# A change to a kernel

A Trainium2 kernel in raw Bass. Each change is traced through the code before it is run; then its result is given, and at the end why.

## The inputs

From the reference program:

~~~python
kernel_name = 'mk_flamingo_gated_d2_seqx_r8_3856e9'
~~~

The reference program's inputs, by name, type and shape:

~~~text
x: float32 [4, 256, 256]
ctx_512: float32 [4, 256, 64]
mask_SxS2_bk1: bool [256, 256]
mask_BxS2_bf0: bool [4, 256]
g_xattn: float32 [2]
g_ffn: float32 [2]
L0_xattn_Wq: float32 [64, 64]
L0_xattn_bq: float32 [64]
L0_xattn_Wk: float32 [64, 64]
L0_xattn_bk: float32 [64]
L0_ffn_router_w: float32 [8, 256]
L0_ffn_shared_gate: float32 [176, 256]
L0_ffn_shared_up: float32 [176, 256]
L0_ffn_shared_down: float32 [256, 176]
L0_ffn_w_gate: float32 [8, 176, 256]
L0_ffn_w_up: float32 [8, 176, 256]
L0_ffn_w_down: float32 [8, 256, 176]
L1_xattn_Wq: float32 [2048, 256]
L1_xattn_w_kc_q: float32 [16, 128, 192]
L1_xattn_w_kc_kv: float32 [16, 128, 64]
L1_xattn_W_qr: float32 [16, 192, 64]
L1_xattn_W_kr: float32 [16, 64, 64]
L1_xattn_Wo: float32 [256, 2048]
L1_ffn_Wr: float32 [256, 8]
L1_ffn_Wg: float32 [8, 256, 256]
L1_ffn_Wu: float32 [8, 256, 256]
L1_ffn_Wd: float32 [8, 256, 256]
~~~

## The kernel

This version passes the check below. Parts that the changes do not touch are left out, as marked.

~~~python
from contextlib import ExitStack
import numpy as np
import concourse.bass as bass
from concourse import mybir
ALU = mybir.AluOpType
ACT = mybir.ActivationFunctionType
F32 = mybir.dt.float32
F32R = mybir.dt.float32r
BF16 = mybir.dt.bfloat16
U8 = mybir.dt.uint8
U32 = mybir.dt.uint32
I32 = mybir.dt.int32
AX = mybir.AxisListType
P = 128
B, S, H = 4, 256, 256
T = S // P
HC = H // P
DC = 64
NE = 8
I0 = 176
J0 = NE * I0 // P
NH = 16
NP = NH // 2
KD, CQ, R = 128, 192, 64
# ... lines 25 to 36 left out
def take(stage, n=1):
    while n != 0:
        if next(stage, "over") == "over":
            assert n is None
            return
        n = n and n - 1
def spread(a, n, b, m):
    for _, s in sorted([((i + 0.5) / n, 0) for i in range(n)] + [((i + 0.5) / m, 1) for i in range(m)]):
# ... lines 45 to 68 stand in the diff
            take(before)
# ... lines 70 to 93 left out
    before, a, heads, w, p, t = a, attn1(B - 1), [ffn1_head(b) for b in range(B)], weights(), plan(), tiles()
# ... lines 95 to 119 left out
    for _ in range(3):
# ... lines 121 to 132 left out
def expert_pieces():
    out = []
    for e in range(NE):
        lo, hi = e * I0, (e + 1) * I0
# ... lines 137 to 140 left out
def flamingo(nc, d, out):
    ctx = ExitStack()
    with ctx:
        def sb(name, shape, dt=F32):
            return ctx.enter_context(nc.sbuf_tensor(name, shape, dt))
        def sem(name):
            return ctx.enter_context(nc.semaphore(name))
        ident = sb("ident", [P, P])
        ident_b = sb("ident_b", [P, P], BF16)
        sel = sb("sel", [P, NH * P], F32R)
# ... lines 151 to 156 left out
        bq0 = sb("bq0", [DC, 1])
        bk0 = sb("bk0", [DC, 1])
        SG = 2 * I0 + NE
        wr1 = sb("wr1", [P, HC, NE])
# ... lines 161 to 167 stand in the diff
        veps = sb("veps", [P, B, T])
# ... lines 169 to 175 stand in the diff
        lgm = sb("lgm", [P, T, NE])
# ... lines 177 to 185 left out
        kv = sb("kv", [P, B * T, DC + 1])
        Kh = sb("Kh", [P, B * S], F32R)
        Kl = sb("Kl", [P, B * S], F32R)
        negm = sb("negm", [P, T, NH])
        negmT = sb("negmT", [P, S], F32R)
        f_d = sb("fold_d", [P, T * H])
# ... lines 192 to 194 left out
        cx = f3A[:, 0:512].rearrange("p (n c) -> p n c", n=B * T)
        cos = f3A[:, 512:640].rearrange("p (t c) -> p t c", t=T)
        sin = f3A[:, 640:768].rearrange("p (t c) -> p t c", t=T)
        accs = f3A[:, 768:1280]
# ... lines 199 to 204 left out
        first = sb("first", [P, 2, NE])
# ... lines 206 to 219 left out
        ranked = sb("ranked", [P, NS * T, 2, NE])
# ... lines 221 to 234 stand in the diff
        NXIN = 4
# ... lines 236 to 238 left out
        def passing(name, shape, dt=F32):
            return layer1.enter_context(nc.sbuf_tensor(name, shape, dt))
# ... lines 241 to 244 left out
        Mq = passing("Mq", [P, 2, HC, NH * DC], F32R)
        w_sgu = passing("w_sgu", [P, HC, SG])
        w_sd = passing("w_sd", [P, 2, H])
        NW, ND = HC * NE * I0, len(PIECES) * H
        late = passing("late", [P, 2 * NW + ND], BF16)
        wg0, wu0 = (late[:, n * NW:(n + 1) * NW].rearrange("p (c n) -> p c n", c=HC) for n in range(2))
        wd0 = late[:, 2 * NW:].rearrange("p (n h) -> p n h", h=H)
        late32 = late[:, :].bitcast(F32)
        mask_add = late32[:, NW:NW + 2048].rearrange("p (n t s) -> p n t s", n=B, t=T)
# ... lines 254 to 263 left out
        cxT = early[0:DC, 0:1024]
        qkT = early[0:DC, 1024:2048].rearrange("p (n a s) -> p n a s", n=2, a=2)
        mask_u8 = early[:, 2048:2048 + 384].bitcast(U8)
        mask_s = mask_u8[:, 0:512].rearrange("p (t s) -> p t s", t=T)
        mask_k = mask_u8[:, 512:1536].rearrange("p (b s) -> p b s", b=B)
# ... lines 269 to 280 stand in the diff
        gv = sb("gv", [P, 2, H])
# ... lines 282 to 296 left out
        bank = [ctx.enter_context(nc.psum_tensor(f"bank{i}", [P, 512], F32)) for i in range(8)]
        def rows(bk):
# ... lines 299 to 306 stand in the diff
        ld_ga = [sem(f"ld_ga_{n}") for n in range(NGA)]
        zeroed = sem("zeroed")
        stored_a = sem("stored_a")
        scattered = sem("scattered")
        y_out = [sem(f"y_out_{n}") for n in range(2)]
        stored = sem("stored")
        S_ = {}
        for n in ("neg_half_set mask_f mask_sum var_eps rstd_ready "
                  "rope_step kT_ready k_hi k_split stats_done fx_ready f0_ready f2_ready f3_ready zero_set perm_set qk_sb qk_ready s0_ready "
# ... lines 316 to 322 stand in the diff
            S_[n] = sem(n)
        cnt = {}
        def done(ins, name, k=1):
            cnt[name] = cnt.get(name, 0) + k
            ins.then_inc(S_[name], k)
        def own(eng, name):
            eng.wait_ge(S_[name], cnt[name])
        def loaded(eng, *names):
            for n in names:
                eng.wait_ge(ld[n], n_ld[n])
        block = ctx.enter_context(nc.Block())
        def load(eng, dst, src, name):
            n_ld[name] += 16
            eng.dma_start(dst, src).then_inc(ld[name], 16)
        FILLS0 = J0 + NE
        def wait_fill0(pe, b, i):
            n = b * FILLS0 + i - 2
            if n >= 0:
                pb, k = divmod(n, FILLS0)
                if k < J0:
                    pe.wait_ge(S_["gu_sb"], pb * J0 + k + 1)
                else:
                    pe.wait_ge(S_["de_sb"], pb * NE + k - J0 + 1)
# ... lines 346 to 377 left out
        def ctx_left(eng, n):
# ... lines 379 to 384 stand in the diff
            return bank[i % 2]
# ... lines 386 to 393 left out
        def w1_free(eng, e):
            if e < 5:
                eng.wait_ge(S_["w_used"], 8 * B)
# ... lines 397 to 407 left out
        def _(sp):
# ... lines 409 to 414 left out
            for b in range(B):
# ... lines 416 to 442 stand in the diff
            load(sp, starts[:], d["starts"], "sort")
            load(sp, first[:], d["first"], "sort")
            sp.wait_ge(S_["zero_set"], 1)
            sp.dma_start(xs.rearrange("(n p) h -> p n h", p=P), zero[:, None, :].to_broadcast([P, SORTED, H])).then_inc(zeroed, 16)
# ... lines 447 to 482 left out
        def _(pool):
# ... lines 484 to 486 left out
            load(pool, mask_k.rearrange("p b k -> p (b k)"), d["mask_k"].to_broadcast([P, B * S]), "mask")
            done(pool.memset(neg_half[:], -0.5), "neg_half_set")
# ... lines 489 to 494 stand in the diff
            done(pool.tensor_scalar(veps[:], mv[:, :, :, 1], EPS, None, ALU.add), "var_eps")
            own(pool, "var_eps")
            done(pool.tensor_tensor(rstd[:].rearrange("p b t -> p (b t)"), veps[:].rearrange("p b t -> p (b t)"),
                                    neg_half[:], ALU.pow), "rstd_ready")
# ... lines 499 to 506 stand in the diff
                own(pool, "rstd_ready")
                done(pool.tensor_scalar(veps[:, b], mv[:, b, :, 1], EPS, None, ALU.add), "var_eps")
# ... lines 509 to 525 left out
            def gather():
                for par in range(2):
                    pool.wait_ge(y_out[par], 16 * ((SORTED + 1 - par) // 2))
# ... lines 529 to 539 left out
            def store(b):
                pool.wait_ge(S_["acc_ready"], 2 * T * (b + 1))
# ... lines 542 to 547 stand in the diff
                cv, rv, kvv = (w.rearrange("p (b t) c -> p b t c", b=B) for w in (cx, rot, kv[:]))
                done(pool.memset(kv[:, :, DC:DC + 1], 1.0), "rope_step")
                done(pool.tensor_tensor(rv[:, :, :, 0:h2], cv[:, :, :, h2:DC], tab(sin, 0, h2), ALU.mult), "rope_step")
                done(pool.tensor_tensor(rv[:, :, :, h2:DC], cv[:, :, :, 0:h2], tab(sin, h2, h2), ALU.mult), "rope_step")
# ... lines 552 to 562 stand in the diff
                if b:
                    own(pool, "cT_lo")
                own(pool, "rstd_ready")
                for n in range(4):
                    pool.wait_ge(S_["q_full"], 4 * b + n + 1)
                    for par in range(2):
# ... lines 569 to 571 left out
                        lo = slice(DC * (1 - par), DC * (1 - par) + DC)
# ... lines 573 to 579 left out
            for n, b in enumerate(LN_ORDER):
                if n in X2 and b:
# ... lines 582 to 595 stand in the diff
                    done(pool.tensor_copy(perm_c[:], xin[:, 0].rearrange("p (a s) -> p a s", a=2)), "perm_set")
# ... lines 597 to 610 left out
                if n == B - 2:
                    pool.wait_ge(S_["s0_masked"], 2 * B)
# ... lines 613 to 615 left out
        def _(act):
            def attn0():
# ... lines 618 to 621 left out
                for b in range(B):
                    act.wait_ge(S_["max0"], b + 1)
# ... lines 624 to 642 stand in the diff
                done(act.activation(flat(fT[:, 0]), bank[0][:], ACT.Copy), "fT0_sb")
# ... lines 644 to 651 left out
                done(act.activation(el[:], lgm[:], ACT.Exp), "router_exp")
                yield
# ... lines 654 to 659 stand in the diff
                if b == 0:
# ... lines 661 to 663 left out
                if b >= 1:
                    act.wait_ge(S_["he_ready"], J0 * b)
                for j in range(J0):
                    act.wait_ge(S_["gu_ready"], b * J0 + j + 1)
# ... lines 668 to 674 left out
                for n in range(8):
                    m = 8 * b + n
                    act.wait_ge(S_["d_ready"], m + 1)
                    if m >= 2:
                        act.wait_ge(S_["cde_ready"], 2 * (m - 1))
# ... lines 680 to 684 left out
            def keys():
                yield
# ... lines 687 to 726 stand in the diff
                act.wait_ge(S_["fT2_ready"], b + 1)
# ... lines 728 to 731 left out
                for n in range(4):
# ... lines 733 to 735 left out
                    for par in range(2):
                        half = slice(DC * par, DC * par + DC)
                        done(act.activation(flat(Qs[half, par, 2 * n:2 * n + 2]), bank1(b, FILL_Q + n)[half, :], ACT.Copy), "q_hi")
                    if b < B - 1:
                        done(act.activation(wait_full(act, b, n), bank1(b, FILL_Q + n)[:], ACT.Copy), "q_full")
# ... lines 741 to 743 left out
                act.wait_ge(S_["mT_ready"], b + 1)
# ... lines 745 to 751 stand in the diff
                        act.wait_ge(S_["sT_ready"], n + 1)
# ... lines 753 to 755 left out
                    if h >= 7 and (h - 7) % 4 == 0:
# ... lines 757 to 761 left out
                        if b < B - 1:
                            done(act.activation(wait_full(act, b, 4 + k), bank_c(b)[:], ACT.Copy), "cT_full")
# ... lines 764 to 767 left out
            def ffn1_head(b):
# ... lines 769 to 772 left out
                else:
                    act.wait_ge(S_["w_used"], 8 * B)
# ... lines 775 to 826 left out
        def _(pe):
            def transpose_f(bk, rows_f, ready):
                for c in range(HC):
                    for t in range(T):
                        ins = pe.transpose(bk[:, c * S + t * P:c * S + (t + 1) * P], rows_f[:, t, c * P:(c + 1) * P], ident[:])
                done(ins, ready)
# ... lines 833 to 842 stand in the diff
                    if b + 1 < B:
                        project(b + 1)
                    pe.wait_ge(S_["qk_sb"], 2 * (b + 1))
# ... lines 846 to 852 stand in the diff
                yield
            def ffn0(b):
                yield
# ... lines 856 to 862 stand in the diff
                        ctx_left(pe, 4 * (b - 1) - 1)
                transpose_f(bank[0], f[:, 0], "fT0_ready")
                yield
# ... lines 866 to 872 stand in the diff
# ... lines 873 to 883 left out
                for t in range(T):
                    ins = pe.transpose(bank[0][0:I0 - P, S + t * P:S + (t + 1) * P], hs[:, t, P:I0], ident[:])
                done(ins, "hsT_ready")
# ... lines 887 to 896 stand in the diff
# ... lines 897 to 899 left out
                def weigh(n):
# ... lines 901 to 905 left out
                    pe.wait_ge(S_["cde_ready"], 2 * (m + 1))
# ... lines 907 to 911 left out
                pe.wait_ge(S_["act_const"], 4)
                pe.wait_ge(S_["hsT_sb"], 2 * (b + 1))
                pe.wait_ge(S_["he_ready"], J0 * (b + 1))
                for n in range(8):
                    t, q = n // 4, n % 4
                    bk = wait_fill0(pe, b, J0 + n)
# ... lines 918 to 930 left out
# ... lines 931 to 983 stand in the diff
            def output(b, t, pr):
                if (t, pr) == (0, 0):
                    pe.wait_ge(S_["cT_lo"], 4 * (b + 1))
                    pe.wait_ge(S_["ctx_ready"], NP * (b + 1))
# ... lines 988 to 992 left out
            def attn1(b):
                kb = slice(b * S, (b + 1) * S)
# ... lines 995 to 1003 stand in the diff
                pe.wait_ge(S_["f2_lo"], b + 1)
                for n in range(4):
                    bk = wait_fill1(pe, b, FILL_Q + n)
                    for j in range(2):
                        pr = 2 * n + j
# ... lines 1009 to 1014 left out
                for h in range(NH):
                    par, pr = h % 2, h // 2
                    bk = wait_fill1(pe, b, FILL_S + h)
                    pe.wait_ge(S_["q_split"], 8 * b + 2 * (pr // 2 + 1))
# ... lines 1019 to 1027 left out
                if b:
                    pe.wait_ge(S_["ctx_ready"], NP * b)
# ... lines 1030 to 1033 left out
                def scores_T(h):
                    par, pr = h % 2, h // 2
# ... lines 1036 to 1062 left out
                def turn_ctx(k):
                    pe.wait_ge(S_["ctx_ready"], NP * b + 2 * k + 2)
# ... lines 1065 to 1072 left out
                    for j in range(2):
                        for t in range(T):
                            pr = 2 * k + j
# ... lines 1076 to 1092 left out
            def ffn1_head(b):
# ... lines 1094 to 1101 left out
                else:
                    pe.wait_ge(S_["ctx_ready"], NP * B)
# ... lines 1104 to 1133 left out
            def tiles():
                more = []
                def turn_x(i):
# ... lines 1137 to 1139 left out
                    elif i == 1:
                        pe.wait_ge(S_["de_sb"], NE * B)
# ... lines 1142 to 1146 left out
                def read_table():
                    pe.wait_ge(S_["table_ready"], 1)
                    _, vs = nc.values_load_multi_w_load_instructions(
# ... lines 1150 to 1162 left out
                def gate_up(i):
# ... lines 1164 to 1168 left out
                    if i == 0:
                        pe.wait_ge(S_["de_sb"], NE * B)
                    elif i == 1:
                        pe.wait_ge(S_["y_sum"], B)
# ... lines 1173 to 1215 left out
        def _(dve):
# ... lines 1217 to 1225 left out
            def ln_apply(b, rows_f, sig):
                for t in range(T):
                    done(dve.tensor_scalar(rows_f[:, t], x[:, b, t], mv[:, b, t, 0:1], rstd[:, b, t:t + 1],
                                           ALU.subtract, ALU.mult), sig)
# ... lines 1230 to 1236 left out
            def attn0():
                def qk(b):
# ... lines 1239 to 1260 stand in the diff
                    dve.wait_ge(S_["act_const"], 1)
                    done(dve.reciprocal(small[:, k, 2], small[:, k, 1]), "attn0_step")
# ... lines 1263 to 1348 left out
            def ffn0(b):
# ... lines 1350 to 1355 left out
                if b:
                    dve.wait_ge(S_["gu_ready"], J0 * b)
# ... lines 1358 to 1371 left out
                for j in range(J0):
                    dve.wait_ge(S_["eg_ready"], J0 * b + j + 1)
                    with nc.allow_low_precision(reason="the reference rounds each step of this sigmoid to bfloat16"):
                        done(dve.reciprocal(eg[:, j], eg[:, j]), "e1")
                    if b and j == 0:
                        dve.wait_ge(S_["d_ready"], NE * b)
# ... lines 1378 to 1385 left out
                for n in range(8):
# ... lines 1387 to 1389 left out
                    dve.wait_ge(S_["de_sb"], m + 1)
                    if m >= 2:
                        dve.wait_ge(S_["w_used"], m - 1)
# ... lines 1393 to 1397 left out
                dve.wait_ge(S_["w_used"], 8 * (b + 1))
                done(dve.tensor_tensor(f[:, 0], rows(bank[3]), f[:, 0], ALU.add), "y_sum")
# ... lines 1400 to 1404 left out
            def keys():
                yield
# ... lines 1407 to 1417 stand in the diff
                done(dve.scalar_tensor_tensor(x[:, b], rows(bank[4]), tgate[:, 1:2], x[:, b], ALU.mult, ALU.add), "x3_ready")
                own(dve, "x3_ready")
                later_norm(b)
            def attn1(b):
# ... lines 1422 to 1428 left out
                for n in range(4):
# ... lines 1430 to 1432 left out
                    for par in range(2 if b == B - 1 else 0):
                        hi = slice(DC * par, DC * par + DC)
                        lo = slice(DC * (1 - par), DC * (1 - par) + DC)
# ... lines 1436 to 1454 left out
                for h in range(NH + 4):
                    if h >= 3 and h % 2 and h <= NH + 1:
                        pr = (h - 3) // 2
                        m = NP * b + pr
                        dve.wait_ge(S_["pv_ready"], 2 * (m + 1))
# ... lines 1460 to 1466 stand in the diff
                        done(dve.tensor_tensor(ctxn[:, :, 2 * pr:2 * pr + 2].rearrange("p t a d -> p a t d"), o[:, :, :, 0:DC],
                                               rden[:, m % 2, :, :, None].to_broadcast([P, 2, T, DC]), ALU.mult), "ctx_ready")
# ... lines 1469 to 1535 left out
            def tiles():
# ... lines 1537 to 1541 left out
                def add(n):
# ... lines 1543 to 1599 left out
def down_pieces(w_down):
    rows = w_down.transpose(0, 2, 1).reshape(J0, P, H)
    out = np.zeros((len(PIECES), P, H), w_down.dtype)
    for n, (_, j, lo, hi) in enumerate(PIECES):
        out[n, lo:hi] = rows[j, lo:hi]
    return out
def kernel(**inputs):
# ... lines 1607 to 1610 left out
    arrays = {
# ... lines 1612 to 1616 left out
        "sgT": i["L0_ffn_shared_gate"].T, "suT": i["L0_ffn_shared_up"].T, "rwT": i["L0_ffn_router_w"].T,
# ... lines 1618 to 1629 stand in the diff
        "first": np.broadcast_to(P * np.stack([np.arange(NE, dtype=np.float32), NE - 1 - np.arange(NE, dtype=np.float32)]), (P, 2, NE)),
# ... lines 1631 to 1639 left out
~~~

## The check

Each version is built for the chip and then run in the instruction-level simulator with its race detector on. The run must end, and the outputs must be finite and agree with the reference within bounds. A version can fail by a data race, a semaphore race, a deadlock, NaN or inf, wrong values, a read of memory that it has not written, or a refusal by the build. The simulator fills memory that was never written with NaN and refuses most reads of bytes that still belong to an earlier tile.

## Change 1, to the kernel above

~~~diff
--- before.py
+++ after.py
@@ -45,24 +45,23 @@
         take((a, b)[s])
 def run_all(attn0, fold, keys, ffn0, attn1, ffn1_head, weights, plan, tiles):
     scores, fo, f, ks, a = attn0(), fold(), ffn0(0), keys(), None
+    take(scores, 2)
+    take(f)
     take(scores)
-    take(fo)
-    take(scores, 2)
+    take(f)
     take(fo)
     take(scores)
     take(f)
-    take(fo)
-    take(ks, 2)
     take(scores)
     take(f)
+    take(fo)
+    take(f)
+    take(fo)
+    spread(f, J0 + 1, fo, 6)
+    take(fo, 2)
     take(ks, None)
-    take(fo)
-    take(f, 3)
-    for n in (3, 3, 2, 2):
-        take(f, n)
-        take(fo)
-    spread(f, J0 + 1 - 10, fo, 4)
-    take(f, NE + 2)
+    spread(f, NE + 2, fo, 4)
+    take(fo, None)
     for b in range(B - 1):
         before, a = a, attn1(b)
         if before:
@@ -161,7 +160,8 @@
         Go = sb("Go", [P, 2, NP, H], F32R)
         probs = sb("probs", [P, 3 * T * S])
         pT = probs[:, :].rearrange("p (n t s) -> p n t s", n=3, t=T)
-        a_kkv = probs[:, 0:NH * DC].rearrange("p (h d) -> p h d", h=NH)
+        ea_s = [probs[:, n * 512:(n + 1) * 512] for n in range(2)]
+        eb_s = [probs[:, 1024 + n * H:1024 + (n + 1) * H] for n in range(2)]
         x = sb("x", [P, B, T, H])
         stats = sb("stats", [P, T, 6])
         mv = sb("mv", [P, B, T, 2])
@@ -169,7 +169,6 @@
         rstd = sb("rstd", [P, B, T])
         f = sb("f", [P, 2, T, H])
         fT = sb("fT", [P, 2, HC, S])
-        sc = fT[:].rearrange("p n c s -> p n (c s)").rearrange("p n (t s) -> p n t s", t=T)
         fTb = sb("fTb", [P, HC, S], BF16)
         small = sb("small", [P, 2, 4, T])
         lg = sb("lg", [P, T, NE])
@@ -221,14 +220,17 @@
         owner = sb("owner", [1, MORE])
         w_at = sb("w_at", [1, 16], I32)
         fold_space = ExitStack()
-        big = fold_space.enter_context(nc.sbuf_tensor("big", [P, 3 * NH * H], F32))
-        a_wq = big[:, 0:4096].rearrange("p (h c) -> p h c", h=NH)
-        a_wo = big[:, 4096:8192].rearrange("p (h c) -> p h c", h=NH)
-        a_kq0 = big[:, 8192:10240].rearrange("p (h k) -> p h k", h=NH)
-        a_kq1 = big[0:R, 10240:12288].rearrange("p (h k) -> p h k", h=NH)
-        mid = fold_space.enter_context(nc.sbuf_tensor("mid", [P, NH // 2 * (CQ + DC)], F32))
-        a_qr = [mid[R * g:R * g + R, 0:NH // 2 * CQ].rearrange("p (h q) -> p h q", h=NH // 2) for g in range(2)]
-        a_kr = [mid[R * g:R * g + R, NH // 2 * CQ:NH // 2 * (CQ + DC)].rearrange("p (h q) -> p h q", h=NH // 2) for g in range(2)]
+        def folding(name, shape):
+            return fold_space.enter_context(nc.sbuf_tensor(name, shape, F32))
+        w_q = folding("w_q", [P, NH, H])
+        w_o = folding("w_o", [P, NH, H])
+        w_kq = folding("w_kq", [P, NH, CQ])
+        w_qra = folding("w_qra", [P, NH, R])
+        w_qrb = folding("w_qrb", [P, NP, R])
+        w_kr = folding("w_kr", [P, NP, DC])
+        w_kv = folding("w_kv", [P, NH, DC])
+        f_s = folding("f_s", [P, 2, H])
+        mt_s = folding("mt_s", [P, 2, H])
         fold_space.close()
         NWIN = 4
         w_in = sb("w_in", [P, NWIN, IC * H])
@@ -269,12 +271,10 @@
         ex = passing("ex", [P, 2, T, S])
         egh = passing("egh", [P, 2 * J0 * S], BF16)
         egh32 = egh[:, :].bitcast(F32)
-        fold_t = accs
-        fold_c0, fold_d = probs[:, 1024:1536], f_d[:, :]
-        fold_c1 = [egh32[0:R, NH * P:NH * P + 512], ex[0:R, 0].rearrange("p t s -> p (t s)")]
         eg, he = (egh[:, n * J0 * S:(n + 1) * J0 * S].rearrange("p (j s) -> p j s", j=J0) for n in range(2))
-        sel32 = egh32[:, 0:NH * P]
         rot = accs.rearrange("p (n c) -> p n c", n=B * T)
+        sc = [accs.rearrange("p (t s) -> p t s", t=T), fT[:, 1].rearrange("p c s -> p (c s)").rearrange("p (t s) -> p t s", t=T)]
+        values0 = [f_d[:, :].rearrange("p (t h) -> p t h", t=T), f[:, 1]]
         layer1.close()
         f3s = sb("f3s", [P, 2, HC * S], F32R)
         gt = sb("gt", [P, 2, H])
@@ -299,8 +299,8 @@
             return bk[:].rearrange("p (t h) -> p t h", t=T)
         def flat(ap):
             return ap.rearrange("p a b -> p (a b)")
-        ld = {n: sem("ld_" + n) for n in ("ident", "sel", "x", "cx", "attn0", "mask", "shared", "wg0", "wu0", "wd0",
-                                          "qr_kr", "kq", "wq", "kkv_wo", "ffn1", "sort")}
+        ld = {n: sem("ld_" + n) for n in ("ident", "x", "cx", "attn0", "mask", "shared", "wg0", "wu0", "wd0",
+                                          "qr_kr", "kq_0", "kq_1", "wq_0", "wq_1", "kkv_wo", "ffn1", "sort")}
         n_ld = {n: 0 for n in ld}
         ld_w1 = [sem(f"ld_w1_{n}") for n in range(NWIN)]
         ld_xin = [sem(f"ld_xin_{n}") for n in range(NXIN)]
@@ -316,7 +316,7 @@
                   "s0_masked max0 exp0 attn0_step x1_ready x2_ready x3_ready half_set w1_hi w1_lo "
                   "fT0_ready fT2_ready fT3_ready fT0_sb f2_hi f2_lo q_full cT_full fT3_sb fTb_ready su_ready gu_ready gu_sb eg_exp eg_ready e1 he_ready "
                   "router_step router_sb router_exp th_ready hs_ready hsT_ready hsT_sb "
-                  "d_ready de_sb cde_ready w_used y_sum c_ready d_fold m_fold g_fold c_sb dfold_sb m_sb g_sb m_lo g_lo act_const "
+                  "d_ready de_sb cde_ready w_used y_sum e_fold ea_sb eb_sb f_fold f_sb mt_fold mt_sb m_fold m_hi m_lo g_fold g_hi g_lo act_const "
                   "q_ready q_hi q_split s_ready m_ready mT_ready mT_sb sT_ready p_ready pv_ready ctx_ready pv_step "
                   "cT_ready cT_hi cT_lo o_ready r1_ready chosen_ready rank_ready plan_step slots_ready table_ready wk_ready "
                   "xT_ready xT_hi xT_lo f3_hi f3_lo comb_ready gu1_ready t1_ready v1_ready h1_ready hT1_ready hT1_hi hT1_lo d1_ready y_sb acc_ready sum_ready").split():
@@ -379,6 +379,16 @@
             eng.wait_ge(S_["cT_full" if n <= 4 * (B - 1) else "cT_lo"], n)
         def bank_v(b, pr):
             return bank[(7, 4)[pr % 2 if b < B - 1 else 0]]
+        def bank_s0(b):
+            return bank[(2, 7)[b % 2]]
+        def bank_k(n):
+            return bank[4 + n]
+        def bank_go(n):
+            return bank[(6, 7, 5)[n % 3]]
+        def fold_out():
+            return bank[7][:, 0:H].rearrange("p (c k) -> p c k", c=HC)
+        def m_of(part, pr):
+            return Mq[:, part, :, pr * P:(pr + 1) * P]
         def bank_c(b):
             return bank[0 if b < B - 1 else 4]
         def bank_x(i):
@@ -416,27 +426,27 @@
                 load(sp, x[:, b], xv[:, b], "x")
             load(sp, ident[:], d["ident"], "ident")
             load(sp, ids[:], d["ids"].to_broadcast([P, NE]), "ident")
-            for g in range(2):
-                load(sp, a_qr[g], d["qrT"][8 * g:8 * g + 8].rearrange("h r q -> r h q"), "qr_kr")
-                load(sp, a_kr[g], d["krT"][8 * g:8 * g + 8].rearrange("h r q -> r h q"), "qr_kr")
-            kq = d["kqT"].rearrange("h q k -> q h k")
-            load(sp, a_kq0, kq[0:P], "kq")
-            load(sp, a_kq1, kq[P:CQ], "kq")
-            load(sp, a_wq, d["L1_xattn_Wq"].rearrange("(h k) c -> k h c", k=KD), "wq")
             load(sp, w_sgu[:, :, 0:I0], d["sgT"].rearrange("(c p) n -> p c n", p=P), "shared")
             load(sp, w_sgu[:, :, I0:2 * I0], d["suT"].rearrange("(c p) n -> p c n", p=P), "shared")
             load(sp, w_sgu[:, :, 2 * I0:SG], d["rwT"].rearrange("(c p) n -> p c n", p=P), "shared")
             load(sp, w_sd[:, 0, :], d["sdT"][0:P, :], "shared")
             load(sp, w_sd[0:I0 - P, 1, :], d["sdT"][P:I0, :], "shared")
+            for g in range(2):
+                hs8 = slice(8 * g, 8 * g + 8)
+                load(sp, w_kq[:, hs8], d["kq"][:, hs8], f"kq_{g}")
+                load(sp, w_q[:, hs8], d["wq"][:, hs8], f"wq_{g}")
+                if g == 0:
+                    load(sp, w_qra[:], d["qra"], "qr_kr")
+                    load(sp, w_qrb[:], d["qrb"], "qr_kr")
+                    load(sp, w_kr[:], d["kr"], "qr_kr")
             load(sp, cx, d["ctx_512"].rearrange("b (t p) c -> p (b t) c", p=P), "cx")
             load(sp, cos, d["cos"].rearrange("(t p) c -> p t c", p=P), "cx")
             load(sp, sin, d["sin"].rearrange("(t p) c -> p t c", p=P), "cx")
-            load(sp, sel32, d["sel"], "sel")
-            load(sp, a_kkv, d["L1_xattn_w_kc_kv"].rearrange("h k c -> k h c"), "kkv_wo")
-            load(sp, a_wo, d["woT"].rearrange("(h k) c -> k h c", k=KD), "kkv_wo")
+            load(sp, w_kv[:], d["kkv"], "kkv_wo")
+            load(sp, w_o[:], d["woT"].rearrange("(h k) c -> k h c", k=KD), "kkv_wo")
             load(sp, wr1[:], d["L1_ffn_Wr"].rearrange("(c p) e -> p c e", p=P), "ffn1")
             sp.wait_ge(S_["g_fold"], 4)
-            sp.wait_ge(S_["m_fold"], 4)
+            sp.wait_ge(S_["m_fold"], NP)
             load(sp, xin[:, 0].rearrange("p (a s) -> p a s", a=2), d["perm_c"], "sort")
             load(sp, tri[:], d["tri"], "sort")
             load(sp, steps[:], d["steps"], "sort")
@@ -489,6 +499,8 @@
             loaded(pool, "mask")
             done(pool.tensor_scalar(mask_sf[:], mask_s, MASKED, None, ALU.mult), "mask_f")
             done(pool.tensor_scalar(mask_kf, mask_k, MASKED, None, ALU.mult), "mask_f")
+            load(pool, wg0, d["wg0T"].rearrange("(c p) n -> p c n", p=P), "wg0")
+            load(pool, wu0, d["wu0T"].rearrange("(c p) n -> p c n", p=P), "wu0")
             own(pool, "mask_f")
             own(pool, "neg_half_set")
             pool.wait_ge(S_["stats_done"], 4 * B)
@@ -499,8 +511,6 @@
             for b in range(B):
                 done(pool.tensor_tensor(mask_add[:, b], mask_sf[:],
                                         mask_kf[:, b:b + 1, :].to_broadcast([P, T, S]), ALU.add), "mask_sum")
-            load(pool, wg0, d["wg0T"].rearrange("(c p) n -> p c n", p=P), "wg0")
-            load(pool, wu0, d["wu0T"].rearrange("(c p) n -> p c n", p=P), "wu0")
             def rstd_of(b):
                 n = cnt["rstd_ready"] - 1
                 pool.wait_ge(S_["stats_done"], 4 * B + 4 * (n + 1))
@@ -542,6 +552,7 @@
                 pool.dma_start(out.rearrange("b (t p) h -> p b t h", p=P)[:, b], x[:, b]).then_inc(stored_a, 16)
             def rotate():
                 loaded(pool, "cx")
+                pool.wait_ge(S_["exp0"], 2 * (B - 1))
                 h2 = DC // 2
                 def tab(w, lo, n):
                     return w[:, None, :, lo:lo + n].to_broadcast([P, B, T, n])
@@ -552,11 +563,6 @@
                 done(pool.tensor_tensor(kvv[:, :, :, 0:DC], cv, tab(cos, 0, DC), ALU.mult), "rope_step")
                 own(pool, "rope_step")
                 done(pool.tensor_tensor(kvv[:, :, :, 0:DC], kvv[:, :, :, 0:DC], rv, ALU.add), "rope_step")
-            def m_split(g):
-                for c in range(HC):
-                    pool.wait_ge(S_["m_sb"], 2 * (2 * g + c + 1))
-                    done(pool.tensor_tensor(Mq[:, 1, c, g * 512:(g + 1) * 512], fold_t, Mq[:, 0, c, g * 512:(g + 1) * 512].bitcast(F32),
-                                            ALU.subtract), "m_lo")
             def less(dst, whole, part, sig):
                 done(pool.tensor_tensor(dst, whole, part.bitcast(F32), ALU.subtract), sig)
             def rows_split(b):
@@ -582,14 +588,7 @@
                     ctx_split(b - 1, (0, 1))
                 if n == 1:
                     rotate()
-                    m_split(0)
-                if n == B:
-                    m_split(1)
-                    for k in range(4):
-                        pool.wait_ge(S_["g_sb"], 2 * (k + 1))
-                        done(pool.tensor_tensor(flat(Go[:, 1, 2 * k:2 * k + 2]), fold_t, flat(Go[:, 0, 2 * k:2 * k + 2]).bitcast(F32),
-                                                ALU.subtract), "g_lo")
-                    own(pool, "g_lo")
+                    own(pool, "rope_step")
                     done(pool.memset(zero, 0.0), "zero_set")
                 if n == len(LN_ORDER) - 2:
                     loaded(pool, "sort")
@@ -624,19 +623,17 @@
                     if b >= 2:
                         act.wait_ge(S_["x1_ready"], b - 1)
                     for t in range(T):
-                        done(act.activation(ex[:, b % 2, t], sc[:, b % 2, t], ACT.Exp, bias=small[:, b % 2, 0, t:t + 1],
+                        done(act.activation(ex[:, b % 2, t], sc[b % 2][:, t], ACT.Exp, bias=small[:, b % 2, 0, t:t + 1],
                                             accum_out=small[:, b % 2, 1, t:t + 1]), "exp0")
                     yield
-                loaded(act, "sel")
-                done(act.activation(sel[:], sel32, ACT.Copy), "act_const")
-                done(act.activation(negmT[:], sel32[:, 0:S], ACT.Copy), "act_const")
+                done(act.activation(sel[:].rearrange("p (h k) -> p h k", h=NH), ident[:, 0:NH, None].to_broadcast([P, NH, P]), ACT.Copy),
+                     "act_const")
+                done(act.activation(negmT[:].rearrange("p (h k) -> p h k", h=2), ident[:, 0:2, None].to_broadcast([P, 2, P]), ACT.Copy),
+                     "act_const")
                 yield
             def ffn0(b):
                 yield
                 act.wait_ge(S_["fT0_ready"], b + 1)
-                if b == 0:
-                    act.wait_ge(S_["max0"], B)
-                    own(act, "exp0")
                 if b >= 1:
                     act.wait_ge(S_["su_ready"], 2 * b)
                     act.wait_ge(S_["fTb_ready"], b)
@@ -654,6 +651,8 @@
                 act.wait_ge(S_["hsT_ready"], b + 1)
                 if b >= 1:
                     act.wait_ge(S_["w_used"], 8 * b)
+                else:
+                    act.wait_ge(S_["mask_sum"], B)
                 done(act.activation(hsT[:, 0], bank[0][:, 0:S], ACT.Copy, scale=0.5), "hsT_sb")
                 done(act.activation(hsT[0:I0 - P, 1], bank[0][0:I0 - P, S:2 * S], ACT.Copy, scale=0.5), "hsT_sb")
                 yield
@@ -687,40 +686,33 @@
                 for n in range(2):
                     act.wait_ge(S_["kT_ready"], n + 1)
                     for lo in (0, DC):
-                        done(act.activation(Kh[lo:lo + DC, n * 512:(n + 1) * 512], bank[1 + n][0:DC, :], ACT.Copy), "k_hi")
+                        done(act.activation(Kh[lo:lo + DC, n * 512:(n + 1) * 512], bank_k(n)[0:DC, :], ACT.Copy), "k_hi")
                     yield
             def fold():
-                for g in range(2):
-                    act.wait_ge(S_["c_ready"], g + 1)
-                    if g:
-                        act.wait_ge(S_["x1_ready"], B)
-                    if g:
-                        act.wait_ge(S_["d_fold"], g)
-                    done(act.activation(fold_c0, bank[4][:], ACT.Copy), "c_sb")
-                    done(act.activation(fold_c1[g], bank[5][0:R, :], ACT.Copy), "c_sb")
-                    yield
-                    act.wait_ge(S_["d_fold"], g + 1)
-                    if g:
-                        act.wait_ge(S_["m_fold"], 2 * g)
-                    done(act.activation(fold_d, bank[6][:], ACT.Copy), "dfold_sb")
-                    yield
-                    for c in range(HC):
-                        act.wait_ge(S_["m_fold"], 2 * g + c + 1)
-                        done(act.activation(Mq[:, 0, c, g * 512:(g + 1) * 512], bank[(7, 4)[c]][:], ACT.Copy), "m_sb")
-                        if g + c:
-                            act.wait_ge(S_["m_lo"], 2 * g + c)
-                        else:
-                            act.wait_ge(S_["rope_step"], 5)
-                        done(act.activation(fold_t, bank[(7, 4)[c]][:], ACT.Copy), "m_sb")
-                        yield
+                for s in range(NP + 3):
+                    if s < NP:
+                        act.wait_ge(S_["e_fold"], s + 1)
+                        if s >= 2:
+                            act.wait_ge(S_["f_fold"], s - 1)
+                        done(act.activation(ea_s[s % 2], bank[4][:], ACT.Copy), "ea_sb")
+                        done(act.activation(eb_s[s % 2], bank[5][:, 0:H], ACT.Copy), "eb_sb")
+                    if s >= 3:
+                        act.wait_ge(S_["m_fold"], s - 2)
+                        done(act.activation(m_of(0, s - 3), fold_out(), ACT.Copy), "m_hi")
+                    if 1 <= s < NP + 1:
+                        act.wait_ge(S_["f_fold"], s)
+                        if s >= 3:
+                            act.wait_ge(S_["mt_fold"], s - 2)
+                        done(act.activation(f_s[:, (s - 1) % 2], bank[6][:, 0:H], ACT.Copy), "f_sb")
+                    if 2 <= s < NP + 2:
+                        act.wait_ge(S_["mt_fold"], s - 1)
+                        if s >= 4:
+                            act.wait_ge(S_["m_fold"], s - 3)
+                        done(act.activation(mt_s[:, (s - 2) % 2], bank[7][:, 0:H], ACT.Copy), "mt_sb")
+                    yield
                 for n in range(4):
                     act.wait_ge(S_["g_fold"], n + 1)
-                    done(act.activation(flat(Go[:, 0, 2 * n:2 * n + 2]), bank[5 + n % 3][:], ACT.Copy), "g_sb")
-                    if n:
-                        act.wait_ge(S_["g_lo"], n)
-                    else:
-                        act.wait_ge(S_["m_lo"], 4)
-                    done(act.activation(fold_t, bank[5 + n % 3][:], ACT.Copy), "g_sb")
+                    done(act.activation(flat(Go[:, 0, 2 * n:2 * n + 2]), bank_go(n)[:], ACT.Copy), "g_hi")
                     yield
             def attn1(b):
                 yield
@@ -745,7 +737,7 @@
                 done(act.activation(negmT[0:NH, :], bank[7][0:NH, 0:S], ACT.Copy), "mT_sb")
                 yield
                 if b == 0:
-                    act.wait_ge(S_["g_fold"], 4)
+                    act.wait_ge(S_["f_fold"], NP)
                 for h in range(NH + 4):
                     if h < NH:
                         n = NH * b + h
@@ -833,10 +825,10 @@
             def attn0():
                 loaded(pe, "attn0")
                 def project(b):
-                    if b >= 2:
-                        pe.wait_ge(S_["qk_sb"], 2 * (b - 1))
+                    if b:
+                        pe.wait_ge(S_["qk_sb"], 2 * b)
                     for a, w in enumerate((wq0, wk0)):
-                        ins = pe.matmul(bank[b % 2][0:DC, a * S:(a + 1) * S], w[:], cxT[:, b * S:(b + 1) * S], start=True, stop=True)
+                        ins = pe.matmul(bank[1][0:DC, a * S:(a + 1) * S], w[:], cxT[:, b * S:(b + 1) * S], start=True, stop=True)
                     done(ins, "qk_ready")
                 project(0)
                 for b in range(B):
@@ -846,7 +838,7 @@
                     if b >= 2:
                         pe.wait_ge(S_["s0_masked"], 2 * (b - 2) + 1)
                     for t in range(T):
-                        ins = pe.matmul(bank[2 + b % 2][:, t * S:(t + 1) * S], qkT[:, b % 2, 0, t * P:(t + 1) * P], qkT[:, b % 2, 1],
+                        ins = pe.matmul(bank_s0(b)[:, t * S:(t + 1) * S], qkT[:, b % 2, 0, t * P:(t + 1) * P], qkT[:, b % 2, 1],
                                         start=True, stop=True)
                     done(ins, "s0_ready")
                     yield
@@ -856,7 +848,6 @@
                 pe.wait_ge(S_["f0_ready"], 2 * (b + 1))
                 if b == 0:
                     loaded(pe, "ident")
-                    pe.wait_ge(S_["qk_sb"], 2 * B)
                 else:
                     pe.wait_ge(S_["hsT_sb"], 2 * b)
                     if b >= 2:
@@ -866,7 +857,6 @@
                 pe.wait_ge(S_["fT0_sb"], b + 1)
                 if b == 0:
                     loaded(pe, "shared")
-                    pe.wait_ge(S_["s0_masked"], 2 * B - 1)
                 else:
                     pe.wait_ge(S_["y_sum"], b)
                     if b >= 2:
@@ -887,10 +877,12 @@
                 yield
                 pe.wait_ge(S_["fTb_ready"], b + 1)
                 loaded(pe, "wg0", "wu0")
-                if b == 0:
-                    pe.wait_ge(S_["k_split"], 4)
                 for j in range(J0):
                     bk = wait_fill0(pe, b, j)
+                    if b == 0 and j == 0:
+                        pe.wait_ge(S_["qk_sb"], 2 * B)
+                    if b == 0 and j == 1:
+                        pe.wait_ge(S_["s0_masked"], 2 * (B - 2) + 1)
                     for a, w in enumerate((wg0, wu0)):
                         for c in range(HC):
                             ins = pe.matmul(bk[:, a * S:(a + 1) * S], w[:, c, j * P:(j + 1) * P], fTb[:, c],
@@ -931,53 +923,75 @@
             def keys():
                 yield
                 pe.wait_ge(S_["rope_step"], 5)
+                pe.wait_ge(S_["eb_sb"], NP)
                 for n in range(2):
                     for k in range(4):
-                        ins = pe.transpose(bank[1 + n][0:DC, k * P:(k + 1) * P], kv[:, 4 * n + k, 0:DC], ident[:])
+                        ins = pe.transpose(bank_k(n)[0:DC, k * P:(k + 1) * P], kv[:, 4 * n + k, 0:DC], ident[:])
                     done(ins, "kT_ready")
                     yield
             def fold():
-                for g in range(2):
-                    if g:
-                        pe.wait_ge(S_["m_sb"], 4 * g)
-                        pe.wait_ge(S_["c_sb"], 2 * g)
-                    loaded(pe, "qr_kr")
-                    for k in range(8):
-                        pe.matmul(bank[4][:, k * DC:(k + 1) * DC], a_qr[g][:, k, 0:P], a_kr[g][:, k], start=True, stop=True)
-                        ins = pe.matmul(bank[5][0:R, k * DC:(k + 1) * DC], a_qr[g][:, k, P:CQ], a_kr[g][:, k], start=True, stop=True)
-                    done(ins, "c_ready")
-                    yield
-                    loaded(pe, "kq")
-                    pe.wait_ge(S_["c_sb"], 2 * (g + 1))
-                    if g:
-                        pe.wait_ge(S_["dfold_sb"], g)
-                    for k in range(8):
-                        h = 8 * g + k
-                        o = bank[6][:, k * DC:(k + 1) * DC]
-                        pe.matmul(o, a_kq0[:, h], fold_c0[:, k * DC:(k + 1) * DC], start=True, stop=False)
-                        ins = pe.matmul(o, a_kq1[:, h], fold_c1[g][:, k * DC:(k + 1) * DC], start=False, stop=True)
-                    done(ins, "d_fold")
-                    yield
-                    loaded(pe, "wq")
-                    pe.wait_ge(S_["dfold_sb"], g + 1)
-                    if g:
-                        pe.wait_ge(S_["m_sb"], 4 * g)
+                def both(first):
+                    return ((first + par, slice(DC * par, DC * par + DC)) for par in range(2))
+                def of_q(p):
+                    if p % 4 == 0:
+                        loaded(pe, f"kq_{p // 4}", f"wq_{p // 4}")
+                    if p:
+                        pe.wait_ge(S_["eb_sb"], p)
+                    for h, half in both(2 * p):
+                        pe.matmul(bank[4][:, (h % 2) * H:(h % 2 + 1) * H], w_kq[:, h, 0:P], w_q[:, h], start=True, stop=True)
+                    for h, half in both(2 * p):
+                        ins = pe.matmul(bank[5][half, 0:H], w_kq[:, h, P:CQ], w_q[:, h], start=True, stop=True)
+                    done(ins, "e_fold")
+                def of_r(p):
+                    if p == 0:
+                        loaded(pe, "qr_kr")
+                    pe.wait_ge(S_["eb_sb"], p + 1)
+                    if p:
+                        pe.wait_ge(S_["f_sb"], p)
+                    for h, half in both(2 * p):
+                        pe.matmul(bank[6][half, 0:H], w_qra[:, h], ea_s[p % 2][:, (h % 2) * H:(h % 2 + 1) * H], start=True, stop=False)
+                        ins = pe.matmul(bank[6][half, 0:H], w_qrb[half, p], eb_s[p % 2][half], start=False, stop=True)
+                    done(ins, "f_fold")
+                def of_d(p):
+                    pe.wait_ge(S_["f_sb"], p + 1)
+                    if p == 0:
+                        pe.wait_ge(S_["s0_masked"], 2 * B - 1)
+                    if p >= 2:
+                        pe.wait_ge(S_["m_lo"], p - 1)
+                    elif p:
+                        pe.wait_ge(S_["mt_sb"], p)
+                    for h, half in both(2 * p):
+                        ins = pe.matmul(bank[7][half, 0:H], w_kr[half, p], f_s[half, p % 2], start=True, stop=True)
+                    done(ins, "mt_fold")
+                def turn(p):
+                    pe.wait_ge(S_["mt_sb"], min(p + 2, NP))
                     for c in range(HC):
-                        for k in range(8):
-                            ins = pe.matmul(bank[(7, 4)[c]][:, k * DC:(k + 1) * DC], a_wq[:, 8 * g + k, c * P:(c + 1) * P],
-                                            fold_d[:, k * DC:(k + 1) * DC], start=True, stop=True)
-                        done(ins, "m_fold")
-                        yield
+                        ins = pe.transpose(bank[7][:, c * P:(c + 1) * P], mt_s[:, p % 2, c * P:(c + 1) * P], ident[:])
+                    done(ins, "m_fold")
+                for s in range(NP + 3):
+                    if s < NP:
+                        of_q(s)
+                    if s >= 3:
+                        turn(s - 3)
+                    if 1 <= s < NP + 1:
+                        of_r(s - 1)
+                    if 2 <= s < NP + 2:
+                        of_d(s - 2)
+                    yield
                 loaded(pe, "kkv_wo")
-                pe.wait_ge(S_["m_sb"], 6)
-                pe.wait_ge(S_["dfold_sb"], 2)
                 for n in range(4):
-                    if n == 3:
-                        pe.wait_ge(S_["g_sb"], 2)
+                    if n == 0:
+                        pe.wait_ge(S_["f_sb"], NP)
+                    elif n == 1:
+                        pe.wait_ge(S_["m_lo"], NP)
+                    elif n == 2:
+                        pe.wait_ge(S_["k_split"], 4)
+                    elif n == 3:
+                        pe.wait_ge(S_["g_lo"], 1)
                     for j in range(2):
                         for par in range(2):
                             h = 2 * (2 * n + j) + par
-                            ins = pe.matmul(bank[5 + n % 3][par * DC:(par + 1) * DC, j * H:(j + 1) * H], a_kkv[:, h], a_wo[:, h],
+                            ins = pe.matmul(bank_go(n)[par * DC:(par + 1) * DC, j * H:(j + 1) * H], w_kv[:, h], w_o[:, h],
                                             start=True, stop=True)
                     done(ins, "g_fold")
                     yield
@@ -995,9 +1009,7 @@
                 yield
                 pe.wait_ge(S_["f2_ready"], 2 * (b + 1))
                 if b == 0:
-                    pe.wait_ge(S_["m_sb"], 8)
-                    pe.wait_ge(S_["g_sb"], 8)
-                    pe.wait_ge(S_["m_lo"], 4)
+                    pe.wait_ge(S_["m_lo"], NP)
                     pe.wait_ge(S_["g_lo"], 4)
                 transpose_f(wait_fill1(pe, b, 0), f[:, 1], "fT2_ready")
                 yield
@@ -1239,22 +1251,22 @@
                     dve.wait_ge(S_["qk_ready"], b + 1)
                     if b >= 2:
                         dve.wait_ge(S_["s0_ready"], b - 1)
-                    done(dve.tensor_scalar(qkT[:, b % 2, 0], bank[b % 2][0:DC, 0:S], bq0[:], float(DC) ** -0.5, ALU.add, ALU.mult), "qk_sb")
-                    done(dve.tensor_scalar(qkT[:, b % 2, 1], bank[b % 2][0:DC, S:2 * S], bk0[:], None, ALU.add), "qk_sb")
+                    done(dve.tensor_scalar(qkT[:, b % 2, 0], bank[1][0:DC, 0:S], bq0[:], float(DC) ** -0.5, ALU.add, ALU.mult), "qk_sb")
+                    done(dve.tensor_scalar(qkT[:, b % 2, 1], bank[1][0:DC, S:2 * S], bk0[:], None, ALU.add), "qk_sb")
                 def scores(b):
                     if b >= 2:
                         dve.wait_ge(S_["exp0"], 2 * (b - 1))
                     if b == 0:
                         dve.wait_ge(S_["rstd_ready"], 1)
-                    ln_apply(b, f[:, b % 2], "fx_ready")
+                    ln_apply(b, values0[b % 2], "fx_ready")
                     own(dve, "fx_ready")
                     dve.wait_ge(S_["s0_ready"], b + 1)
-                    done(dve.tensor_tensor(sc[:, b % 2], rows(bank[2 + b % 2]), f[:, b % 2], ALU.mult), "s0_masked")
+                    done(dve.tensor_tensor(sc[b % 2], rows(bank_s0(b)), values0[b % 2], ALU.mult), "s0_masked")
                     own(dve, "s0_masked")
                     dve.wait_ge(S_["mask_sum"], b + 1)
-                    done(dve.tensor_tensor(sc[:, b % 2], sc[:, b % 2], mask_add[:, b], ALU.add), "s0_masked")
+                    done(dve.tensor_tensor(sc[b % 2], sc[b % 2], mask_add[:, b], ALU.add), "s0_masked")
                     own(dve, "s0_masked")
-                    done(dve.tensor_reduce(small[:, b % 2, 0], sc[:, b % 2], AX.X, ALU.max, negate=True), "max0")
+                    done(dve.tensor_reduce(small[:, b % 2, 0], sc[b % 2], AX.X, ALU.max, negate=True), "max0")
                 def add(b):
                     k = b % 2
                     dve.wait_ge(S_["exp0"], 2 * (b + 1))
@@ -1407,11 +1419,19 @@
                 for n in range(2):
                     dve.wait_ge(S_["k_hi"], 2 * n + 2)
                     for lo in (0, DC):
-                        done(dve.tensor_tensor(Kl[lo:lo + DC, n * 512:(n + 1) * 512], bank[1 + n][0:DC, :],
+                        done(dve.tensor_tensor(Kl[lo:lo + DC, n * 512:(n + 1) * 512], bank_k(n)[0:DC, :],
                                                Kh[0:DC, n * 512:(n + 1) * 512].bitcast(F32), ALU.subtract), "k_split")
                     yield
             def fold():
-                for _ in range(12):
+                for s in range(NP + 3):
+                    if s >= 3:
+                        dve.wait_ge(S_["m_hi"], s - 2)
+                        done(dve.tensor_tensor(m_of(1, s - 3), fold_out(), m_of(0, s - 3).bitcast(F32), ALU.subtract), "m_lo")
+                    yield
+                for n in range(4):
+                    dve.wait_ge(S_["g_hi"], n + 1)
+                    done(dve.tensor_tensor(flat(Go[:, 1, 2 * n:2 * n + 2]), bank_go(n)[:], flat(Go[:, 0, 2 * n:2 * n + 2]).bitcast(F32),
+                                           ALU.subtract), "g_lo")
                     yield
             def add_output(b):
                 dve.wait_ge(S_["o_ready"], b + 1)
@@ -1460,7 +1480,7 @@
                         if b and pr == 0:
                             dve.wait_ge(S_["cT_ready"], 4 * b)
                         if b == 0 and pr == 0:
-                            dve.wait_ge(S_["c_ready"], 2)
+                            dve.wait_ge(S_["g_fold"], 4)
                         o = bank_v(b, pr)[:, 0:4 * (DC + 1)].rearrange("p (a t c) -> p a t c", a=2, t=T)
                         done(dve.reciprocal(rden[:, m % 2], o[:, :, :, DC]), "pv_step")
                         own(dve, "pv_step")
@@ -1618,12 +1638,13 @@
         "sdT": i["L0_ffn_shared_down"].T,
         "wg0T": i["L0_ffn_w_gate"].reshape(NE * I0, H).T, "wu0T": i["L0_ffn_w_up"].reshape(NE * I0, H).T,
         "wd0T": down_pieces(i["L0_ffn_w_down"]),
-        "L1_xattn_Wq": i["L1_xattn_Wq"], "kqT": i["L1_xattn_w_kc_q"].transpose(0, 2, 1),
-        "qrT": i["L1_xattn_W_qr"].transpose(0, 2, 1), "krT": i["L1_xattn_W_kr"].transpose(0, 2, 1),
-        "L1_xattn_w_kc_kv": i["L1_xattn_w_kc_kv"], "woT": i["L1_xattn_Wo"].T,
+        "wq": i["L1_xattn_Wq"].reshape(NH, KD, H).transpose(1, 0, 2), "kq": i["L1_xattn_w_kc_q"].transpose(1, 0, 2),
+        "qra": i["L1_xattn_W_qr"][:, 0:P].transpose(1, 0, 2),
+        "qrb": i["L1_xattn_W_qr"][:, P:CQ].reshape(NP, 2, R, R).transpose(1, 2, 0, 3).reshape(P, NP, R),
+        "kr": i["L1_xattn_W_kr"].reshape(NP, 2, DC, R).transpose(1, 3, 0, 2).reshape(P, NP, DC),
+        "kkv": i["L1_xattn_w_kc_kv"].transpose(1, 0, 2), "woT": i["L1_xattn_Wo"].T,
         "L1_ffn_Wr": i["L1_ffn_Wr"], "L1_ffn_Wg": i["L1_ffn_Wg"], "L1_ffn_Wu": i["L1_ffn_Wu"], "L1_ffn_Wd": i["L1_ffn_Wd"],
         "ident": np.eye(P, dtype=np.float32), "ids": np.arange(NE, dtype=np.float32)[None], "cos": cos, "sin": sin,
-        "sel": np.repeat(np.eye(P, NH, dtype=np.float32), P, axis=1),
         "tri": np.broadcast_to(P * np.tril(np.ones((NE, NE), np.float32), -1), (P, NE, NE)),
         "steps": np.broadcast_to(P * np.arange(1, 2 * NS, dtype=np.float32), (P, 2 * NS - 1)),
         "starts": np.broadcast_to(P * np.arange(MORE, dtype=np.float32), (P, MORE)),
~~~

### Trace

**Step 1. The hunks in order.**
- `run_all`: new interleaving of scores, fold, keys and ffn0.
- `probs`: views `ea_s` and `eb_s` replace `a_kkv`.
- `sc` leaves `fT` as a pair; it becomes a list over `accs` and `fT[:, 1]`. `values0` lies over `f_d` and `f[:, 1]`.
- The fold space holds nine tensors instead of `big` and `mid`.
- `fold_t`, `fold_c0`, `fold_c1` and `sel32` are gone.
- Load semaphores: `sel` is dropped, `kq` and `wq` are split in two. New names include `e_fold`, `ea_sb`, `eb_sb`, `f_fold`, `f_sb`, `mt_fold`, `mt_sb`, `m_hi`, `g_hi`.
- Bank helpers: `bank_s0` (2, 7), `bank_k` (4, 5), `bank_go` (6, 7, 5), `fold_out` (7).
- SP loads are reordered, with a wait on `m_fold` NP.
- Pool: wg0/wu0 loads earlier, `rotate` waits `exp0` 6, `m_split` is gone, `zero` is cleared at n == 1.
- ACT: `sel` and `negmT` come from `ident`; ffn0 waits change; the fold has NP+3 = 11 steps.
- PE: attn0 projects in bank 1 only; ffn0 waits change; keys and fold are rewritten.
- DVE: `values0`, the new fold with `m_lo` and `g_lo`, and `g_fold` 4 in attn1.
- Host arrays: layouts for the new fold.

**Step 2. Fold algebra.** Do the new layouts give the same M? The old path formed C[q,d] = sum over r of qr·kr, then kq·C, then wqᵀ times that. The new path forms E[q,c] = kqᵀ·wq (K = 128), F[r,c] = qrᵀ·E over 128 + 64 rows, mt[d,c] = kr·F, and the transpose of mt. `qrb` puts par·64 + q on partitions, and `kr` puts par·64 + r there. `w_qrb[half, p]` and `w_kr[half, p]` therefore meet `eb_s[..][half]` and `f_s[half, ..]` on the same partitions. The product is the same.

**Step 3. Accumulation in bank 6.** The two heads of a pair write partitions 0–63 and 64–127, which are different quadrants, and each group runs start then stop. The Trainium skill's PSUM page says that a clear covers the bank times the quadrants written, so neither head disturbs the other.

**Step 4. ACT reads `ident` with no `loaded(act, "ident")` in the printed lines.** Is that ordered? On ACT the calls run scores ×2, f, scores, f, and so on. The second f take runs `act.wait_ge(S_["fT0_ready"], b + 1)`. PE reaches `fT0_ready` only after `loaded(pe, "ident")`. The constants come in the fifth scores take, after that. The transitive chain covers the read. Values: `sel[p, h*P+k]` = ident[p,h], equal to the old repeat.

**Step 5. `sc[0]` and `rot` share `accs`.** `sc[0]` serves b = 0 and 2; its last reader is the b = 2 exp, `exp0` counts 5 and 6. `pool.wait_ge(S_["exp0"], 2 * (B - 1))` is 6, which closes it. The location of `zero` is in left-out lines; its memset follows `own(pool, "rope_step")`.

**Step 6. Scores banks.** b = 2 uses bank 2 and b = 3 uses bank 7. `of_d(0)` waits `s0_masked` 2·4−1 = 7, the first DVE write of b = 3, which is the reader of bank 7. Banks 4 and 5 are reused by keys after `eb_sb` 8; ACT issues each `ea_sb` copy before its `eb_sb` copy in a strict FIFO.

**Step 7. The pipeline, PE side.** Per step s the order in the text is `of_q(s)`, `turn(s - 3)`, `of_r(s - 1)`, `of_d(s - 2)`, then the yield.
- s = 0: `of_q(0)`, `e_fold` = 1.
- s = 1: `of_q(1)` waits `eb_sb` 1, `e_fold` = 2; `of_r(0)` waits `eb_sb` 1, `f_fold` = 1.
- s = 2: `of_q(2)` waits `eb_sb` 2; `of_r(1)` waits `eb_sb` 2 and `f_sb` 1; `of_d(0)` waits `f_sb` 1, `mt_fold` = 1.
- s = 3: `of_q(3)` waits `eb_sb` 3, `e_fold` = 4; then `turn(0)` runs `pe.wait_ge(S_["mt_sb"], min(p + 2, NP))`, which is min(2, 8) = 2.

**Step 8. Who raises `mt_sb` to 2?** The one printed writer is ACT's `done(act.activation(mt_s[:, (s - 2) % 2], bank[7][:, 0:H], ACT.Copy), "mt_sb")`, with k = 1, once per step for s = 2 to 9.
- ACT s = 2: waits `e_fold` 3, then `f_fold` 2, then `mt_fold` 1, and `mt_sb` becomes 1.
- ACT s = 3: waits `e_fold` 4 and `f_fold` 2 and copies E; then, since s >= 3, waits `m_fold` 1. That increment comes from `turn(0)`. The copy that makes `mt_sb` 2 is later in this same ACT step and also waits `mt_fold` 2.

`mt_fold` 2 comes from `of_d(1)`, called on PE at s = 3 after `turn(0)`.

**Step 9. Could another order supply it?** Is `of_d(1)` ever traced before `turn(0)`? The generator body is straight-line within a step and `run_all` only chooses when whole steps run. PE's MATMULs start and complete in program order, and the wait at `turn(0)` holds everything behind it. So PE waits for `mt_sb` 2, which needs `of_d(1)` behind that wait and an ACT copy behind a wait on `m_fold` 1, itself raised by `turn(0)`. Both cycles are closed on every schedule. The name `mt_sb` is new in this change, so unchanged hidden lines cannot raise it.

**Step 10. Is the count perhaps meant for a later trip?** For p = 3 (s = 6), it asks for 5, while only `of_d(0..3)` has been issued, giving at most 4. Only the last trip, p = 7 with min = 8, could be met. The first trip already fails.

**Step 11. The remaining places.** Fold space grows from 57344 to 61440 bytes per partition, 4096 more; the total cannot be formed from printed lines. In the g part, n = 0 waits `f_sb` 8 for bank 6, n = 1 waits `m_lo` 8 for bank 7, n = 2 waits `k_split` 4 for bank 5, and n = 3 waits `g_lo` 1 for bank 6 again; these fit. The f takes before and after are both 5 + (J0+1) + (NE+2). `ea_s` and `eb_s` in `probs` are released for attn1 by `f_fold` NP. `mask_add` starts at late32 element NW, past wg0 and wu0, so the earlier loads miss it.

**Step 12. Weighing.** No earlier race shows in the printed lines. The wait in `turn(0)` needs a count that only work behind it can produce, on every schedule. The forecast is that PE stops at fold step 3, ACT stops at `m_fold` 1, and the run ends in a deadlock.

Verdict before the run: it deadlocks (chance of passing: 2 in 100).

### Result

The version deadlocked.

~~~text
DeadlockException: Deadlock detected!
simulate(): machine quiescent with 22 timeline(s) still parked — deadlock:
  core 0 I-1939: parked on SemWait { wait: SyncWait { sync_type: semaphore, id: 203, ant_name: Some("mt_sb"), wait_mode: sem_ge_imm, wait_value: Some(2), wait_reg: None }, receive_overhead_ns: 29 }
  core 0 I-269: parked on SemWait { wait: SyncWait { sync_type: semaphore, id: 148, ant_name: Some("stats_done"), wait_mode: sem_ge_imm, wait_value: Some(36), wait_reg: None }, receive_overhead_ns: 8 }
  core 0 I-5890: parked on SemWait { wait: SyncWait { sync_type: semaphore, id: 205, ant_name: Some("m_hi"), wait_mode: sem_ge_imm, wait_value: Some(1), wait_reg: None }, receive_overhead_ns: 7 }
[cut]
~~~

## Trying a fix

Steps 7 to 9 found it: I-1939 is parked on `mt_sb` 2 in `turn(0)`, and I-5890 on `m_hi` 1, behind ACT's `m_fold` 1. `turn(p)` needs only `mt_sb` p + 1; bank 7 then needs `of_d(p)` to wait for `m_lo` p, not p - 1.

~~~diff
--- before.py
+++ after.py
@@ -957,13 +957,11 @@
                     if p == 0:
                         pe.wait_ge(S_["s0_masked"], 2 * B - 1)
-                    if p >= 2:
-                        pe.wait_ge(S_["m_lo"], p - 1)
-                    elif p:
-                        pe.wait_ge(S_["mt_sb"], p)
+                    if p:
+                        pe.wait_ge(S_["m_lo"], p)
                     for h, half in both(2 * p):
                         ins = pe.matmul(bank[7][half, 0:H], w_kr[half, p], f_s[half, p % 2], start=True, stop=True)
                     done(ins, "mt_fold")
                 def turn(p):
-                    pe.wait_ge(S_["mt_sb"], min(p + 2, NP))
+                    pe.wait_ge(S_["mt_sb"], p + 1)
                     for c in range(HC):
                         ins = pe.transpose(bank[7][:, c * P:(c + 1) * P], mt_s[:, p % 2, c * P:(c + 1) * P], ident[:])
~~~

At step s, `turn(s - 3)` needs `mt_sb` s - 2 from ACT's previous step. Its `m_fold` lets ACT raise `m_hi`, DVE then raises `m_lo` to s - 2, and only then does `of_d(s - 2)` overwrite bank 7. ACT's order of copies matches this. No space changes. The risks are the tighter link to DVE inside a step, and a race or an overlap in left-out lines that the deadlock hid. Chance of passing: 80 in 100.

The patched version passed the check.

The run confirms that the order of streams is now satisfiable and the values agree, in the simulator only; the patched version was not run on a chip. The patch cures the fault. `of_d(p)` now waits until DVE has read `turn(p - 1)`'s result, which one shared bank requires. The `m_lo` hunk was not run alone, so its need rests on the code. No other printed place needs mending.

## Why change 1 failed

The deciding rule comes from the code: enough increments to reach the awaited count must be able to arrive without any work that stands behind the wait, directly or through another stream. Here one increment of `mt_sb` could arrive, and the wait asked for two. Before the change, PE's fold waited, apart from its loads, only for copies of matmuls it had already issued, such as `pe.wait_ge(S_["m_sb"], 4 * g)`. By the debugging page of the Trainium skill, unsatisfiable waits are a usual cause of hangs, so a chip would hang too.

The trace in hindsight. The forecast of a deadlock was right, and steps 7 to 9 decided it. Recounted: `turn(3)` asks for 5 with at most 4 issued, `turn(6)` for 8 with 7, and only `turn(7)` could be met; the fold space is 57344 against 61440 bytes.

The trace never tested the `m_lo` counts in `of_d`. With only `turn` mended, `of_d(1)` would have needed just `f_sb` 2 and `mt_sb` 1, and could have overwritten bank 7 before ACT and DVE had read `turn(0)`'s result. The later trips were one short in the same way. That hazard was never run; the patched version closes it.

Step 5 left the place of `zero` to unprinted lines, and step 11 the full space total. The failing run got past the build, which settles the total; the passing run showed no race at `zero`.

To carry over. When a software-pipelined loop hands one PSUM bank back and forth, count for the first trip, and then for the later ones, how many increments can arrive without anything that stands behind each wait. Then check that each overwrite waits for the readers of the result just before it, not the one two trips back.
